# A change to a kernel

A Trainium2 kernel in raw Bass. Each change is traced through the code before it is run; then its result is given, and at the end why.

## The inputs

The reference program's inputs, by name, type and shape:

~~~text
L0_attn_x: float32 [4, 1024, 1024]
L0_attn_Wq: float32 [1024, 1024]
L0_attn_Wk: float32 [256, 1024]
L0_attn_Wv: float32 [256, 1024]
L0_attn_Wo: float32 [1024, 1024]
L0_ffn_in_gamma: float32 [1024]
L0_ffn_in_beta: float32 [1024]
L0_ffn_agg_w: float32 [1024, 1024]
L0_ffn_agg_b: float32 [1024]
L0_ffn_pn_gamma: float32 [1024]
L0_ffn_pn_beta: float32 [1024]
L0_ffn_d1_w: float32 [1024, 4096]
L0_ffn_d1_b: float32 [4096]
L0_ffn_d2_w: float32 [4096, 1024]
L0_ffn_d2_b: float32 [1024]
L0_ffn_bc_w: float32 [1024, 1024]
L0_ffn_bc_b: float32 [1024]
L0_ffn_gate_w: float32 [1024, 1024]
L0_ffn_gate_b: float32 [1024]
L0_ffn_out_gamma: float32 [1024]
L0_ffn_out_beta: float32 [1024]
~~~

## The kernel

This version passes the check below. Parts that the changes do not touch are left out, as marked.

~~~python
from contextlib import ExitStack
import concourse.bass as bass
from concourse import mybir
F32 = mybir.dt.float32
F32R = mybir.dt.float32r
ACT = mybir.ActivationFunctionType
ALU = mybir.AluOpType
AX = mybir.AxisListType
P = 128
B, T, C = 4, 1024, 1024
HEADS, KV, HS = 16, 4, 64
WINDOW, SINK = 512, 4
HID = 4096
KB = C // P
TB = T // P
HB = HID // P
BANK = 512
WB = WINDOW // P
PADDED = P + 4
WIDE = (WB + 1) * PADDED - 4
# ... lines 21 to 27 left out
GROUP = HEADS // KV
UNITS = KV * TB
PT_SLOTS = 6
# ... lines 31 to 46 left out
    for half in range(2):
        last = dve.bn_stats(st[0:rows, half, :], src[:, half * BANK:(half + 1) * BANK])
# ... lines 49 to 52 left out
def ln_rstd(pool, ln, n, mv, rstd, rows, eps, minus_half):
    pool.wait_ge(ln.var_done, n + 1)
    pool.tensor_tensor(rstd[0:rows, 1:2], mv[0:rows, 1:2], eps[0:rows, :], ALU.add).then_inc(ln.eps_added, 1)
# ... lines 56 to 58 left out
def ln_apply(dve, ln, n, dst, src, mv, rstd, rows):
    dve.wait_ge(ln.rstd_done, n + 1)
    return dve.tensor_scalar(dst, src, mv[0:rows, 0:1], rstd[0:rows, 0:1], ALU.subtract, ALU.mult)
def unit_of(s):
    return s // TB, s % TB
def head_of(g, pair, half):
    return GROUP * (g // 2 * 2 + half) + g % 2 * 2 + pair
def has_sink(qb):
    return qb > WB
def turns_of(qb):
    return blocks_of(qb) + has_sink(qb)
def turns_before(u):
    b, s = divmod(u, UNITS)
    whole = sum(turns_of(qb) for qb in range(TB))
    return (KV * b + s // TB) * whole + sum(turns_of(qb) for qb in range(s % TB))
def blocks_before(u):
    b, s = divmod(u, UNITS)
    whole = sum(blocks_of(qb) for qb in range(TB))
    return (KV * b + s // TB) * whole + sum(blocks_of(qb) for qb in range(s % TB))
def turn_two_ago(u, i):
    i -= 2
    while i < 0:
        u -= 1
        i += turns_of(u % TB)
    return u, i
def packed_before(u):
    return (TB - WB - 1) * (u // TB) + max(0, u % TB - WB - 1)
def unit_with_block(m):
    whole = sum(blocks_of(qb) for qb in range(TB))
# ... lines 88 to 92 left out
def attend(nc, shared, y_stored, WT, Y, BC, XS, x, gate_w, Wq, Wk, Wv, in_gamma, in_beta, agg_w, agg_b, pn_gamma, pn_beta, d1_w, d1_b, d2_w, d2_b,
           bc_w, bc_b):
    with ExitStack() as ctx:
        def sb(name, shape, dt=F32):
            return ctx.enter_context(nc.sbuf_tensor(name, shape, dt))
        def ps(name, cols):
            return ctx.enter_context(nc.psum_tensor(name, [P, cols], F32))
# ... lines 100 to 106 stand in the diff
        v = sb("v", [P, 3, TB, 2, HS])
        q = sb("q", [P, GROUP, T], F32R)
        q_hi, q_lo = q[:, 0:GROUP // 2, :], q[:, GROUP // 2:GROUP, :]
        probs = sb("probs", [P, 2 * GROUP, WIDTH])
        xn = [sb(f"xn{t}", [P, C])[:, :] for t in range(2)]
        pt = sb("pt", [P, PT_SLOTS, GROUP, P])
        mask = sb("mask", [P, WIDTH])
        mask4 = sb("mask4", [P, WIDE])
        neg_max, row_sum, inv_sum = (sb(n, [P, 2 * GROUP]) for n in ("neg_max", "row_sum", "inv_sum"))
        fold = sb("fold", [P, 2, B])
        st = [sb(f"st{s}", [P, 2, 6]) for s in range(2)]
        mv = [sb(f"mv{s}", [P, 2]) for s in range(2)]
        rstd = [sb(f"rstd{s}", [P, 2]) for s in range(2)]
# ... lines 120 to 136 stand in the diff
        probs_flat, pt_flat = probs[:, :, :].rearrange("p s n -> p (s n)"), pt[:, :, :, :].rearrange("p s h q -> p (s h q)")
        first_raw = [probs_flat[:, C * i:C * i + C] for i in range(5)]
        first_x = xn + [pt_flat[:, C * i:C * i + C] for i in range(3)]
        vec_rows = y[0][0:4 * KB + HB, 0:P]
        s_ps = [ps(f"s_ps{n}", 2 * BANK) for n in range(2)]
        t_ps = [ps(f"t_ps{n}", BANK) for n in range(2)]
        o_ps, j_ps = ps("o_ps", BANK), ps("j_ps", BANK)
        f_ps = o_ps
        f_cols = f_ps[:, 0:KB * B]
# ... lines 146 to 153 left out
        vec_turned, vec_ready = sem("vec_turned"), sem("vec_ready")
        fw_loaded = [sem(f"fw_loaded{s}") for s in range(2)]
        raw_gate_loaded = [sem(f"raw_gate{n}") for n in range(2)]
        gate_high, gate_split, ahead_loaded = sem("gate_high"), sem("gate_split"), sem("ahead_loaded")
        bc_stored, xs_stored = sem("bc_stored"), sem("xs_stored")
# ... lines 159 to 166 stand in the diff
        inv_ready, normed = sem("inv_ready"), sem("normed")
        turned, pt_ready, pv_done, y_ready = sem("turned"), sem("pt_ready"), sem("pv_done"), sem("y_ready")
        fw_used, rows_ready, f_turned = sem("fw_used"), sem("rows_ready"), sem("f_turned")
# ... lines 170 to 181 left out
        def fw_source(n):
# ... lines 183 to 187 left out
            if t < D1_TILES:
                return d1_view[t // KB, t % KB]
# ... lines 190 to 199 left out
        HIDDEN_AT = [{2 + KB: 0, 2 + D1_TILES: 1}] * (B - 1) + [{2 + KB: 0, D1_TILES - 1: 1}]
# ... lines 201 to 204 left out
        STEPS = 3 * KB
# ... lines 206 to 262 left out
        def weight_rows(t):
            if t < K0:
                return [Wq[bass.ts(head_of(t // 2, t % 2, half), HS), :] for half in range(2)]
            W, row = (Wk, t - K0) if t < V0 else (Wv, t - V0)
# ... lines 267 to 285 left out
        def v_parts(b, t):
            return v[:, 0:2 + b % 2:1 + b % 2, t, :, :]
# ... lines 288 to 291 left out
        with nc.Block() as block:
            @block.sync
            def _(sp):
# ... lines 295 to 302 left out
                def v_weights(slot):
                    sp.wait_ge(w_stored[slot], 16 * (KV + 1))
# ... lines 305 to 317 left out
                def load_raw(n):
# ... lines 319 to 323 left out
                    for half, rows_of in enumerate(weight_rows(t)):
                        sp.dma_start(raw_of(t)[bass.ts(half, HS), :], rows_of).then_inc(raw_loaded[n % 2], 16)
                def wait_made(*made):
                    sp.wait_ge(j_full, NUMBER[made] + 1)
                def store_y(u):
                    b, s = divmod(u, UNITS)
                    g, qb = unit_of(s)
# ... lines 331 to 342 left out
                def load_ahead():
                    wait_made("q", B - 1, 4 * KV - 1)
# ... lines 345 to 354 left out
                for n, vec in enumerate((in_gamma, in_beta, pn_gamma, pn_beta)):
                    sp.dma_start(vec_rows[KB * n:KB * n + KB, :], vec.rearrange("(k p) -> k p", p=P)).then_inc(small_loaded, 16)
                sp.dma_start(vec_rows[4 * KB:4 * KB + HB, :], d1_b.rearrange("(k p) -> k p", p=P)).then_inc(small_loaded, 16)
# ... lines 358 to 363 left out
                for i in (3, 4):
                    for half, rows_of in enumerate(weight_rows(FIRST[i])):
                        sp.dma_start(first_raw[i][bass.ts(half, HS), :], rows_of).then_inc(first_raw_loaded[i], 16)
# ... lines 367 to 440 left out
            def _(pool):
                pool.memset(ident[:, :], 0.0)
# ... lines 443 to 447 left out
                pool.affine_select(out=ident[:, :], in_=ident[:, :], compare_op=ALU.not_equal, fill=1.0,
                                   base=0, pattern=[[-1, P]], channel_multiplier=1).then_inc(ident_ready, 1)
                def build_masks():
# ... lines 451 to 453 left out
                    for m in (mask, mask4):
                        pool.memset(m[:, 0:WB * PADDED].rearrange("p (n c) -> p n c", c=PADDED)[:, :, P:PADDED], NEG)
                        pool.affine_select(out=m[:, 0:P], in_=m[:, 0:P], compare_op=ALU.is_ge, fill=NEG,
                                           base=-1, pattern=[[1, P]], channel_multiplier=-1)
                        pool.affine_select(out=m[:, WB * PADDED:WIDE], in_=m[:, WB * PADDED:WIDE], compare_op=ALU.is_ge, fill=NEG,
# ... lines 459 to 472 stand in the diff
                            pool.wait_ge(j_full, NUMBER["x", 0, 2 * (t - 5) + 1] + 1)
                        pool.dma_start(x_in(0, t), x[0, bass.ts(t, P), :]).then_inc(first_x_loaded[t % 5], 16)
                        return
# ... lines 476 to 488 left out
                def k_sinks(b, m):
                    pool.wait_ge(j_taken, NUMBER["k", b, 2 * m] + 1)
                    for k in (k_hi, k_lo):
                        last = pool.tensor_copy(k[:, m, :, P:PADDED],
                                                k[:, m, 0, 0:SINK].unsqueeze(1).to_broadcast([P, TB, SINK]))
                    last.then_inc(k_sink_ready, 1)
                def v_sinks(b):
# ... lines 496 to 511 stand in the diff
                        ln_rstd(pool, ln, FIRST_LNS[0], mv[0], rstd[0], B, eps_x, minus_half)
                    if t == 2:
                        ln_rstd(pool, ln, FIRST_LNS[1], mv[1], rstd[1], B, eps_ffn, minus_half)
# ... lines 515 to 519 left out
                for b in range(B):
                    for s in range(UNITS):
                        if s == 0 and b:
# ... lines 523 to 528 stand in the diff
                            if s == 27:
                                k_sinks(b + 1, 0)
                            if 0 <= s - TURN0 + 1 < TB:
# ... lines 532 to 534 left out
                        if has_sink(unit_of(s)[1]):
                            pack_sinks(UNITS * b + s)
            @block.scalar
            def _(act):
                def copy_rows(tiles):
                    act.wait_ge(fw_used, tiles)
                    act.activation(rows[:, :], f_ps[:, :], ACT.Copy).then_inc(rows_ready, 1)
                def take_high(kind, b, n):
# ... lines 543 to 545 left out
                    if kind == "w":
                        if b < K0:
                            act.wait_ge(w_stored[weight_slot(b)], 16)
                        dst, src = w[:, weight_slot(b), bass.ts(n, BANK)], bank
# ... lines 550 to 552 left out
                    elif kind == "v":
                        dst = v_parts(b, n)
                        src = bank[:, KV * HS:2 * KV * HS].rearrange("p (m g d) -> p m g d", m=2, g=2)
# ... lines 556 to 558 left out
                    else:
                        dst, src = q_hi[:, n % 2, bass.ts(n // 2 % 2, BANK)], bank
                    act.activation(dst, src, ACT.Copy).then_inc(j_hi, 1)
                def turned_high(u, item, half):
                    act.wait_ge(x_full, 2 * turned_no(item) + half + 1)
                    if item[0] == "w":
                        t = item[1]
                        act.wait_ge(w_stored[weight_slot(t)], 16 * stores_before(t))
                        dst, src = w[:, weight_slot(t), bass.ts(half, BANK)], x_bank(u, half)
# ... lines 568 to 573 left out
                    act.activation(dst, src, ACT.Copy).then_inc(x_high, 1)
                def take_turned(u, i):
                    bank = t_ps[(turns_before(u) + i) % 2]
                    m = blocks_before(u) + i
                    act.wait_ge(turned, turns_before(u) + i + 1)
                    if m >= PT_SLOTS:
                        act.wait_ge(pv_done, unit_with_block(m - PT_SLOTS) + 1)
                    act.activation(pt[:, m % PT_SLOTS, :, :], bank[:, :].rearrange("p (h q) -> p h q", q=P), ACT.Copy
                                   ).then_inc(pt_ready, 1)
                def exponentials(b, s, head):
                    _, qb = unit_of(s)
                    u = UNITS * b + s
                    width = width_of(qb)
                    slot = GROUP * (u % 2) + head
                    act.wait_ge(masked, GROUP * u + head + 1)
                    act.activation(probs[:, slot, 0:width], probs[:, slot, 0:width], ACT.Exp,
                                   bias=neg_max[:, slot:slot + 1], scale=-1.0,
                                   accum_out=row_sum[:, slot:slot + 1]).then_inc(exp_done, 1)
                def step(b, s):
# ... lines 593 to 615 left out
                    if b == B - 1:
                        for k in GATE_AT.get(s, ()):
                            act.wait_ge(j_full, NUMBER["q", B - 1, 4 * KV - 1] + 1)
                            act.wait_ge(xs_stored, 32 * TB * B)
                            act.wait_ge(raw_gate_loaded[k % 2], 16 * (k // 2) + 16)
                            act.activation(x_hi[:, k, :], xn[k % 2], ACT.Copy).then_inc(gate_high, 1)
                    if HIDDEN_AT[b].get(s) == 1:
                        act.wait_ge(hid_ready, 2 * b + 2)
                        act.activation(cols_view, h_pre[:, :, :], ACT.Gelu).then_inc(gelu_done, 1)
                for i in range(3):
                    act.dma_start(first_raw[i], (Wv[0:P, :], Wv[P:2 * P, :], Wk[0:P, :])[i]
                                  ).then_inc(first_raw_loaded[i], 16)
# ... lines 628 to 651 left out
                for i in range(WB + 1):
                    take_turned(UNITS * B - 1, i)
            @block.tensor
            def _(pe):
                pe.wait_ge(ident_ready, 1)
                pe.wait_ge(fold_ready, 1)
                def turn_rows(n):
# ... lines 659 to 661 left out
                    for k in range(KB):
                        last = pe.matmul(f_cols[:, B * k:B * k + B], small_rows[0:64, bass.ts(k, P)],
                                         ident[0:64, COLS:COLS + B], start=True, stop=True)
# ... lines 665 to 688 left out
                def turn(b, n):
                    t, half = divmod(n, 2)
                    wait_bank(("x", b, n))
                    pe.wait_ge(xn_ready, TB * b + t + 1)
# ... lines 693 to 709 left out
                def turn_later(u, item):
# ... lines 711 to 714 left out
                    else:
                        _, b, t = item
                        src = x_in(b, t)
                        pe.wait_ge(xn_ready, TB * b + t + 1)
                    for half in range(2):
                        wait_taken(*turn_two_ago(u - 1, min(turns_of((u - 1) % TB), 2) + half))
# ... lines 721 to 731 left out
                def v_proj(b, t):
# ... lines 733 to 736 left out
                    if t == 0 and b:
                        for slot in range(2):
                            pe.wait_ge(w_loaded[slot], 16 * (KV + 1) * (b - 1) + 16)
# ... lines 740 to 746 left out
                def proj(kind, b, n, a, z):
                    slot, ch = (n % 2, n // 2 % 2) if kind == "q" else (2, n % 2)
                    if a == 0:
# ... lines 750 to 756 left out
                        elif kind == "q":
                            pe.wait_ge(w_loaded[slot], 16 * (KV + 1) * (b - 1) + 16 * (n // 4) + 32)
# ... lines 759 to 772 left out
                def scores(b, s, pair):
                    g, qb = unit_of(s)
                    u = UNITS * b + s
                    n = blocks_of(qb)
# ... lines 777 to 784 left out
                    if s % TB == 1 and g % 2 == 0 and pair == 0:
                        pe.wait_ge(k_sink_ready, 2 * b + g // 2 + 1)
                    if u or pair:
                        pe.wait_ge(masked, GROUP * u + 2 * pair)
                    first, width = (qb - n + 1) * PADDED, width_of(qb)
                    parts = 1 if width <= BANK else 2
                    width //= parts
                    for part in range(parts):
                        for m, (qs, k) in enumerate(((q_hi, k_hi), (q_hi, k_lo), (q_lo, k_hi))):
                            for head in range(2):
                                h = slice(HS * head, HS * head + HS)
                                last = pe.matmul(s_ps[head][:, BANK * part:BANK * part + width],
                                                 qs[h, pair, bass.ts(qb, P)],
                                                 k[h, g // 2, :, :].rearrange("p t c -> p (t c)")[
                                                     :, first + width * part:first + width * part + width],
                                                 start=m == 0, stop=m == 2)
                    last.then_inc(scores_ready, 2)
                def wait_taken(u, i):
                    if i < blocks_of(u % TB):
                        pe.wait_ge(pt_ready, blocks_before(u) + i + 1)
                    else:
                        pe.wait_ge(sinks_out, packed_before(u) + 1)
                def turn_probs(u, i):
                    qb = u % TB
                    if i == 0:
                        pe.wait_ge(normed, GROUP * u + GROUP)
                    if turns_before(u) + i >= 2:
                        wait_taken(*(turn_two_ago(u, i)))
                    for step_no in (u, u + 1):
                        item = turned_in(*divmod(step_no, UNITS))
                        if item and (step_no == u or i >= 2):
                            pe.wait_ge(x_taken, 2 * turned_no(item) + 2)
# ... lines 817 to 823 stand in the diff
                        last = pe.transpose(t_ps[(turns_before(u) + i) % 2][:, bass.ts(head, P)],
                                            probs[:, GROUP * (u % 2) + head, PADDED * i:PADDED * i + P], ident[:, :])
                    last.then_inc(turned, 1)
                def values(u):
                    b, s = divmod(u, UNITS)
                    g, qb = unit_of(s)
                    n, m = blocks_of(qb), g // 2
# ... lines 831 to 843 left out
                        pe.wait_ge(thought_ready, 4 + 2 * B)
                    if last_step and b + 1 < B:
                        pe.wait_ge(thought_ready, 4 + 2 * b)
# ... lines 847 to 863 stand in the diff
                    pe.wait_ge(y_ready, UNITS * b + s - 1)
                    spread = ident[:, :].rearrange("p (j n) -> p j n", n=COLS)[:, :, 0:B]
                    for i in range(4):
                        last = pe.matmul(f_ps[:, 4 * B * i:4 * B * i + 4 * B], rows[:, bass.ts(i, P)], spread,
                                         start=True, stop=True)
                    last.then_inc(hid_turned, 1)
                def ffn_step(b, s):
# ... lines 871 to 874 left out
                    for t in TILES_AT[b][s]:
                        n = AGG_TILES + STEP_TILES * b + t
                        first, last = t == TILES_AT[b][s][0], t == TILES_AT[b][s][-1]
                        if t < D1_TILES:
                            if t == 0:
                                pe.wait_ge(cols_ready, 2 + b)
                            k = t % KB
# ... lines 882 to 889 left out
                def step(b, s):
                    u = UNITS * b + s
                    turns = turns_of((u - 1) % TB) if u else 0
# ... lines 893 to 896 left out
                    def fill(i):
# ... lines 898 to 924 left out
                    fill(3)
                turn_weights(0)
                turn_weights(1)
                for t in range(TB + 1):
# ... lines 929 to 933 left out
                    if t == 3:
                        pe.wait_ge(vec_ready, 1)
# ... lines 936 to 957 left out
                for i in range(WB + 2):
# ... lines 959 to 961 left out
            def _(dve):
                dve.memset(small_rows[:, :], 0.0).then_inc(rows_zeroed, 1)
                dve.wait_ge(ident_ready, 1)
                for ch in range(2):
# ... lines 966 to 971 stand in the diff
                        last = dve.tensor_scalar(cols_view[:, k, :], f_cols[:, B * k:B * k + B],
                                                 affine[:, gamma, k:k + 1], affine[:, gamma + 1, k:k + 1],
                                                 ALU.mult, ALU.add)
                    last.then_inc(cols_ready, 1)
                def add_rows(n, dst, carry):
                    dve.wait_ge(folded, n + 1)
                    for ch in range(2):
                        part = bass.ts(ch, BANK)
                        out = dst[:, part] if carry is None else rows[COLS * ch:COLS * ch + B, :]
                        last = dve.tensor_tensor(out, f_ps[COLS * ch:COLS * ch + B, :], bias_rows[:, part], ALU.add)
                        if carry is None:
                            last.then_inc(thought_ready, 1)
                    if carry is not None:
                        last.then_inc(biased, 1)
                        dve.wait_ge(biased, n)
                        for ch in range(2):
                            part = bass.ts(ch, BANK)
                            dve.tensor_tensor(dst[:, part], carry[:, part], rows[COLS * ch:COLS * ch + B, :],
                                              ALU.add).then_inc(thought_ready, 1)
# ... lines 991 to 996 left out
                def normalise(b, t):
                    ln_apply(dve, ln, x_ln(b, t), x_in(b, t), x_in(b, t), mv[t % 2], rstd[t % 2], P
                             ).then_inc(xn_ready, 1)
                def take_low(kind, b, n):
# ... lines 1001 to 1003 left out
                    if kind == "v":
                        dst = v_parts(b, n)
                        dve.tensor_tensor(dst, bank[:, 0:KV * HS].rearrange("p (m g d) -> p m g d", m=2, g=2), dst,
                                          ALU.add).then_inc(j_taken, 1)
                        return
                    if kind == "w":
                        if b < K0:
                            dve.wait_ge(w_stored[weight_slot(b)], 16)
                        dst, hi = w[:, weight_slot(b), C + BANK * n:C + BANK * n + BANK], w[:, weight_slot(b), bass.ts(n, BANK)]
# ... lines 1013 to 1024 left out
                    dve.tensor_tensor(dst, src, hi.bitcast(F32), ALU.subtract).then_inc(j_taken, 1)
                def turned_low(u, item, half):
                    dve.wait_ge(x_high, 2 * turned_no(item) + half + 1)
                    if item[0] == "w":
# ... lines 1029 to 1031 left out
                        src, hi = x_bank(u, half), w[:, weight_slot(t), bass.ts(half, BANK)]
                    else:
# ... lines 1034 to 1036 left out
                        at = (slice(None), slice(4 * half, 4 * half + 4), bass.ts(t, P))
                        dst, src, hi = x_lo[at], x_bank(u, half).rearrange("p (k n) -> p k n", n=P), x_hi[at]
                    dve.tensor_tensor(dst, src, hi.bitcast(F32), ALU.subtract).then_inc(x_taken, 1)
                def mask_scores(b, s, head):
                    _, qb = unit_of(s)
                    u = UNITS * b + s
                    width = width_of(qb)
                    parts = 1 if width <= BANK else 2
                    m = mask4[:, 0:width] if qb == WB else mask[:, WIDE - blocks_of(qb) * PADDED + SINK:][:, 0:width]
                    slot = GROUP * (u % 2) + head
                    if u == 0 and head == 0:
                        dve.wait_ge(masks_ready, 4)
                    dve.wait_ge(scores_ready, GROUP * u + head + 1)
                    dve.tensor_tensor_reduce(out=probs[:, slot, 0:width].rearrange("p (a n) -> p a n", a=parts),
                                             in0=s_ps[head % 2][:, :].rearrange("p (a n) -> p a n", n=BANK)[
                                                 :, 0:parts, 0:width // parts],
                                             in1=m.rearrange("p (a n) -> p a n", a=parts),
                                             scale=-SCALE, scalar=-NEG, op0=ALU.add, op1=ALU.min,
                                             accum_out=neg_max[:, slot:slot + 1]).then_inc(masked, 1)
                def invert(b, s, pair):
                    u = UNITS * b + s
                    part = slice(GROUP * (u % 2) + 2 * pair, GROUP * (u % 2) + 2 * pair + 2)
                    dve.wait_ge(exp_done, GROUP * u + 2 * pair + 2)
                    dve.reciprocal(inv_sum[:, part], row_sum[:, part]).then_inc(inv_ready, 1)
                def divide(b, s, head):
                    _, qb = unit_of(s)
                    u = UNITS * b + s
                    width = width_of(qb)
                    slot = GROUP * (u % 2) + head
                    if head % 2 == 0:
                        dve.wait_ge(inv_ready, 2 * u + head // 2 + 1)
                    dve.tensor_scalar(probs[:, slot, 0:width], probs[:, slot, 0:width], inv_sum[:, slot:slot + 1], None,
                                      ALU.mult).then_inc(normed, 1)
                def take_y(u):
                    dve.wait_ge(pv_done, u + 1)
                    if u >= 2:
                        dve.wait_ge(y_stored[u % 2], 32 * (u // 2))
# ... lines 1074 to 1087 stand in the diff
                    dve.wait_ge(hid_turned, 2 * b + half + 1)
                    if b == 0 and half == 0:
# ... lines 1090 to 1096 stand in the diff
                    dve.wait_ge(fw_used, AGG_TILES + STEP_TILES * b + n + 1)
                    if sums_before(b, s):
                        dve.wait_ge(summed, sums_before(b, s))
                    if TILES_AT[b][s][0] in group:
                        if TILES_AT[b][s][0] in (0, STEP_TILES):
                            dve.wait_ge(folded, 1 + b + (TILES_AT[b][s][0] == STEP_TILES))
                        last = dve.tensor_copy(rows[:, :], f_ps[:, :])
                    else:
                        last = dve.tensor_tensor(rows[:, :], f_ps[:, :], rows[:, :], ALU.add)
                    last.then_inc(summed, 1)
                    if n in (KB - 1, D1_TILES - 1, STEP_TILES - 1, STEP_TILES + AGG_TILES - 1):
# ... lines 1108 to 1116 left out
                def step(b, s):
# ... lines 1118 to 1139 left out
                    if b == B - 1 and s == TURN_AT:
                        dve.wait_ge(f_turned, 2 + B)
                        dve.tensor_copy(cols_view[:, 0:KB, :], f_cols.rearrange("p (k b) -> p k b", b=B)
# ... lines 1143 to 1161 left out
                    if u and has_sink((u - 1) % TB):
# ... lines 1163 to 1166 left out
                    if ahead is not None:
                        normalise(b + 1, ahead)
                    if b and s == 0:
                        apply_thought(b)
                    take_place(2)
                    take_place(3)
                    if b == B - 1:
                        for k in GATE_AT.get(s, ()):
                            dve.wait_ge(gate_high, k + 1)
                            dve.tensor_tensor(x_lo[:, k, :], xn[k % 2], x_hi[:, k, :].bitcast(F32),
                                              ALU.subtract).then_inc(gate_split, 1)
                def first_thought(n):
# ... lines 1179 to 1185 left out
                for t in range(TB + 1):
# ... lines 1187 to 1199 left out
                        take_low("x", 0, 2 * t - 2)
                        take_low("x", 0, 2 * t - 1)
                    if t == 1:
# ... lines 1203 to 1211 stand in the diff
                        stats(0, t + 1)
                    if t >= 2:
                        take_low("v", 0, t - 2)
# ... lines 1215 to 1217 left out
                    if t == 3:
                        dve.wait_ge(vec_ready, 1)
# ... lines 1220 to 1240 left out
def finish(nc, shared, y_stored, Wo, Y, BC, XS, x, gate_b, out_gamma, out_beta, out):
    TILES = B * TB
    with ExitStack() as ctx:
        def sb(name, shape, dt=F32):
            return ctx.enter_context(nc.sbuf_tensor(name, shape, dt))
        def ps(name):
            return ctx.enter_context(nc.psum_tensor(name, [P, C], F32))
        def sem(name):
            return ctx.enter_context(nc.semaphore(name))
        wo = sb("wo", [P, O_TILES, 2, KB, P], F32R)
        g_hi, g_lo, operands, ident, _ = shared
        gate_bias, gamma, beta, bc = (sb(n, [P, C]) for n in ("gate_bias", "gamma", "beta", "bc"))
        xt = [sb(f"b_x{s}", [P, C]) for s in range(2)]
# ... lines 1254 to 1265 left out
        raw = [yt[1], a, res, xn[1], gamma, beta]
# ... lines 1267 to 1277 left out
        xn_ready = sem("b_xn_ready")
# ... lines 1279 to 1294 left out
        GROUP = TB // 2
# ... lines 1296 to 1307 left out
        with nc.Block() as block:
            @block.sync
            def _(sp):
                def load_split(t, s):
                    for part, xs in enumerate((x_hi, x_lo)):
                        sp.dma_start(xs[s][:, :, :].rearrange("p k n -> p (k n)").bitcast(F32),
                                     xs_rows[bass.ds(2 * P * t + P * part, P), :]).then_inc(xs_loaded[s], 16)
                start_counted(sp, stored, *xs_loaded, *xs_loaded, dma=True)
                sp.dma_start(xt[0][:, :], x_flat[0:P, :]).then_inc(x_loaded[0], 16)
                for n in range(O_TILES):
                    if n >= RAW:
                        sp.wait_ge(w_lo_ready, n - RAW + 1)
                    sp.dma_start(raw[n % RAW][:, :], Wo[bass.ts(n, P), :]).then_inc(raw_loaded[n % RAW], 16)
                    if n == 3:
                        for k in range(2):
                            sp.wait_ge(y_stored[k], 16 * B * KV * TB)
# ... lines 1324 to 1331 left out
                def load_bc(group):
                    if not isinstance(group, int) or group:
                        sp.wait_ge(mixed, after(GROUP * group))
# ... lines 1335 to 1361 left out
            def _(act):
                for n in range(O_TILES):
                    act.wait_ge(wo_turned, n + 1)
                    act.activation(wo_flat(n, 0), wo_ps(n)[:, :], ACT.Copy).then_inc(w_hi_ready, 1)
                def hi_part(dst, src, ready):
                    act.activation(dst[:, :, :].rearrange("p k n -> p (k n)"), src[:, :], ACT.Copy).then_inc(ready, 1)
# ... lines 1368 to 1419 left out
            def _(dve):
                start_counted(dve, res_ready, gated, y_lo_ready, mixed, z_ready)
                def apply_input(n, s):
                    ln_apply(dve, ln, n, xn[s][:, :], xt[s][:, :], mv[s], rstd[s], P).then_inc(xn_ready, 1)
# ... lines 1424 to 1426 left out
                for n in range(O_TILES):
                    dve.wait_ge(w_hi_ready, n + 1)
                    dve.tensor_tensor(wo_flat(n, 1), wo_ps(n)[:, :], wo_flat(n, 0).bitcast(F32),
                                      ALU.subtract).then_inc(w_lo_ready, 1)
                def lo_part(dst, src, hi, hi_ready, n, ready):
                    dve.wait_ge(hi_ready, n)
                    dve.tensor_tensor(dst[:, :, :].rearrange("p k n -> p (k n)"), src[:, :],
                                      hi[:, :, :].rearrange("p k n -> p (k n)").bitcast(F32),
                                      ALU.subtract).then_inc(ready, 1)
                lo_part(y_lo, yt[0], y_hi, y_hi_ready, 1, y_lo_ready)
                dve.wait_ge(vec_loaded, 16 * 3)
                def body(t, s, pair, group):
                    dve.wait_ge(res_ready, after(t))
                    dve.wait_ge(gate_done, t + 1)
                    dve.tensor_tensor(a[:, :], gate_ps[s][:, :], gate_bias[:, :], ALU.add).then_inc(z_ready, 1)
# ... lines 1442 to 1452 left out
                    dve.tensor_tensor(a[:, :], a[:, :], xn[s][:, :], ALU.add).then_inc(added, 1)
# ... lines 1454 to 1459 left out
                    dve.tensor_tensor(a[:, :], a[:, :], beta[:, :], ALU.add).then_inc(shifted, 1)
# ... lines 1461 to 1468 left out
                    dve.tensor_tensor(res[:, :], a[:, :], xt[s][:, :], ALU.add).then_inc(res_ready, 1)
                tiles(dve, body)
def program(nc, x, Wq, Wk, Wv, Wo, in_gamma, in_beta, agg_w, agg_b, pn_gamma, pn_beta, d1_w, d1_b, d2_w, d2_b,
# ... lines 1472 to 1476 left out
    with ExitStack() as ctx:
        shared = [ctx.enter_context(nc.sbuf_tensor(name, shape, F32R))
                  for name, shape in (("x_hi", [P, KB, T]), ("x_lo", [P, KB, T]), ("w", [P, 3, 2 * C]))]
        shared.append(ctx.enter_context(nc.sbuf_tensor("ident", [P, P], F32)))
        shared.append([ctx.enter_context(nc.sbuf_tensor(f"y{n}", [P, 2 * P], F32)) for n in range(2)])
# ... lines 1482 to 1508 left out
~~~

## The check

Each version is built for the chip and then run in the instruction-level simulator with its race detector on. The run must end, and the outputs must be finite and agree with the reference within bounds. A version can fail by a data race, a semaphore race, a deadlock, NaN or inf, wrong values, a read of memory that it has not written, or a refusal by the build. The simulator fills memory that was never written with NaN and refuses most reads of bytes that still belong to an earlier tile. The race detector takes semaphore waits and drains, with what follows from them, as order. Queue order serves between TensorE's matmuls and transposes, except in the row-tile case below; on another engine it does not order a compute instruction's write after an earlier compute instruction's read, whatever the distance. It also counts as data races, when nothing orders them, two engines on one PSUM bank and 32-partition quadrant, reads included; two matmuls from different row tiles of one tiling mode into one bank and quadrant; and two Pool instructions in which different Q7 cores both read or both write the same 16 partitions, the cores being counted from each operand's start partition. A wait on an engine's compute instruction covers its earlier compute instructions. Most reads of SBUF or PSUM bytes last written under another tensor's name are refused, padding included.

## Change 1, to the kernel above

~~~diff
--- before.py
+++ after.py
@@ -100,7 +100,7 @@
         def sem(name):
             return ctx.enter_context(nc.semaphore(name))
         WIDTH = WIDE + SINK
-        SINKS = GROUP * SINK
+        SINKS = 3 * GROUP * SINK
         x_hi, x_lo, w, ident, y = shared
         k_hi = sb("k_hi", [P, K_TILES, TB, PADDED], F32R)
         k_lo = sb("k_lo", [P, K_TILES, TB, PADDED], F32R)
@@ -120,17 +120,19 @@
         eps_x, eps_ffn, minus_half = sb("eps_x", [P, 1]), sb("eps_ffn", [P, 1]), sb("minus_half", [P, 1])
         fw = [sb(f"fw{s}", [P, 4 * BANK]) for s in range(2)]
         rows = sb("rows", [P, BANK])
-        small_rows = sb("small_rows", [P, C + KV * HS])
+        small_rows = sb("small_rows", [P, C + 2 * P])
         thought = small_rows[0:B, 0:C]
         t_rows = small_rows[COLS:COLS + B, 0:C]
         bias_rows = small_rows[64:64 + B, 0:C]
-        pt_sink = [small_rows[96:96 + SINKS, BANK * n:BANK * n + BANK].rearrange("p (h q) -> p h q", h=GROUP)
-                   for n in range(2)]
-        v_sink = small_rows[96:96 + SINKS, C:C + KV * HS].rearrange("p (g d) -> p g d", d=HS)
-        own_head = sb("own_head", [SINKS, GROUP])
-        sink_cols = [sb(f"sink_cols{n}", [P, GROUP, SINK]) for n in range(2)]
+        sink_rows = slice(64, 64 + SINKS)
+        low_rows = slice(96, 96 + GROUP * SINK)
+        v_raw = small_rows[:, C:C + 2 * P].rearrange("p (m n) -> p m n", m=2)
+        v_sink = sb("v_sink", [P, 2, P], F32R)
+        pt_sink = sb("pt_sink", [P, 2, P], F32R)
+        own_pair = sb("own_pair", [SINKS, 2])
+        sink_cols = [sb(f"sink_cols{n}", [P, 3, GROUP, SINK], F32R) for n in range(2)]
         affine = sb("affine", [P, 4, KB])
-        d1_bias_rows = sb("d1_bias_rows", [P, HB, B])
+        d1_bias = sb("d1_bias", [P, HB])
         h_pre = sb("h_pre", [P, HB, B])
         cols = sb("cols", [P, HB * B + COLS - B])
         cols_view = cols[:, 0:HB * B].rearrange("p (k b) -> p k b", b=B)
@@ -159,8 +161,10 @@
         filled, masks_ready, ident_ready, fold_ready = (sem("filled"), sem("masks_ready"), sem("ident_ready"),
                                                         sem("fold_ready"))
         ln = LayerNormStats(sem("ln_stats"), sem("ln_var"), sem("ln_rstd"), sem("ln_eps"), sem("ln_wait_over"))
-        xn_ready, k_sink_ready, v_sink_ready = sem("xn_ready"), sem("k_sink_r"), sem("v_sink_r")
-        own_ready, sinks_packed, sinks_out = sem("own_ready"), sem("sinks_packed"), sem("sinks_out")
+        xn_ready, k_sink_ready = sem("xn_ready"), sem("k_sink_r")
+        v_sink_loaded, v_sink_high, v_sink_ready = sem("v_sink_l"), sem("v_sink_h"), sem("v_sink_r")
+        own_ready, sinks_high, sinks_packed, sinks_out = (sem("own_ready"), sem("sinks_high"), sem("sinks_packed"),
+                                                          sem("sinks_out"))
         j_full, j_hi, j_taken = sem("j_full"), sem("j_hi"), sem("j_taken")
         x_full, x_high, x_taken = sem("x_full"), sem("x_high"), sem("x_taken")
         scores_ready, masked, exp_done = sem("scores_ready"), sem("masked"), sem("exp_done")
@@ -459,14 +463,6 @@
                                            base=0, pattern=[[-1, P]], channel_multiplier=1).then_inc(masks_ready, 1)
                     pool.wait_ge(masks_ready, 3)
                     pool.memset(mask4[:, 0:SINK], 0.0).then_inc(masks_ready, 1)
-                    pool.memset(own_head[:, :], 1.0).then_inc(own_ready, 1)
-                    pool.wait_ge(own_ready, 1)
-                    pool.affine_select(out=own_head[:, :], in_=own_head[:, :], compare_op=ALU.is_ge, fill=0.0,
-                                       base=0, pattern=[[-SINK, GROUP]], channel_multiplier=1).then_inc(own_ready, 1)
-                    pool.wait_ge(own_ready, 2)
-                    pool.affine_select(out=own_head[:, :], in_=own_head[:, :], compare_op=ALU.is_ge, fill=0.0,
-                                       base=SINK - 1, pattern=[[SINK, GROUP]], channel_multiplier=-1
-                                       ).then_inc(own_ready, 1)
                 def load_x(b, t):
                     if b == 0:
                         if t >= 5:
@@ -496,16 +492,29 @@
                     pool.wait_ge(j_taken, NUMBER["v", b, 0] + 1)
                     if b:
                         pool.wait_ge(pv_done, UNITS * b)
-                    for head in range(GROUP):
-                        pool.dma_start(v_sink[SINK * head:SINK * head + SINK, :, :].rearrange("p (m g) d -> p m g d", g=2),
-                                       v_parts(b, 0)[0:SINK]).then_inc(v_sink_ready, 16)
+                        pool.wait_ge(v_sink_ready, b)
+                    for part in range(3):
+                        for head in range(GROUP):
+                            row, half = 64 + GROUP * SINK * part + SINK * head, head % 2
+                            pool.dma_start(v_raw[row:row + SINK, :, HS * half:HS * half + HS],
+                                           v_parts(b, 0)[0:SINK, :, half, :]).then_inc(v_sink_loaded, 16)
+                def split_v_sinks(b):
+                    pool.wait_ge(v_sink_loaded, 16 * 3 * GROUP * (b + 1))
+                    pool.tensor_copy(v_sink[sink_rows, :, :], v_raw[sink_rows, :, :]).then_inc(v_sink_high, 1)
+                    pool.wait_ge(v_sink_high, b + 1)
+                    pool.tensor_tensor(v_sink[low_rows, :, :], v_raw[low_rows, :, :], v_sink[low_rows, :, :].bitcast(F32),
+                                       ALU.subtract).then_inc(v_sink_ready, 1)
                 def pack_sinks(u):
                     slots = slice(GROUP * (u % 2), GROUP * (u % 2) + GROUP)
                     pool.wait_ge(normed, GROUP * u + GROUP)
                     if u >= 2:
                         pool.wait_ge(turned, turns_before(u - 1))
-                    pool.tensor_copy(sink_cols[u % 2][:, :, :], probs[:, slots, WIDE:WIDE + SINK]
-                                     ).then_inc(sinks_packed, 1)
+                    raw, cols_of = probs[:, slots, WIDE:WIDE + SINK], sink_cols[u % 2]
+                    pool.tensor_copy(cols_of[:, 0:3:2, :, :], raw.unsqueeze(1).to_broadcast([P, 2, GROUP, SINK])
+                                     ).then_inc(sinks_high, 1)
+                    pool.wait_ge(sinks_high, packed_before(u) + 1)
+                    pool.tensor_tensor(cols_of[:, 1, :, :], raw, cols_of[:, 0, :, :].bitcast(F32), ALU.subtract
+                                       ).then_inc(sinks_packed, 1)
                 for t in range(TB):
                     x_rstd(0, t)
                     if t == 1:
@@ -523,6 +532,8 @@
                             thought_rstd(b)
                         if s == 2:
                             v_sinks(b)
+                        if s == 4:
+                            split_v_sinks(b)
                         if s == 8:
                             k_sinks(b, 1)
                         if b + 1 < B:
@@ -817,7 +828,7 @@
                     if i == blocks_of(qb):
                         pe.wait_ge(sinks_packed, packed_before(u) + 1)
                         pe.transpose(t_ps[(turns_before(u) + i) % 2][0:SINKS, 0:P],
-                                     sink_cols[u % 2][:, :, :].rearrange("p h k -> p (h k)"), ident[:, :]
+                                     sink_cols[u % 2][:, :, :, :].rearrange("p m h k -> p (m h k)").bitcast(F32), ident[:, :]
                                      ).then_inc(turned, 1)
                         return
                     for head in range(GROUP):
@@ -847,17 +858,18 @@
                     if s == 0:
                         pe.wait_ge(cols_ready, 2 + b)
                     if s == WB + 1:
-                        pe.wait_ge(v_sink_ready, 16 * GROUP * (b + 1))
-                    for i in range(turns_of(qb)):
+                        pe.wait_ge(v_sink_ready, b + 1)
+                    for i in range(n):
                         wait_taken(u, i)
                         for half in range(2):
-                            if i < n:
-                                lhs = v[:, m * (1 + b % 2), qb - n + 1 + i, half, :]
-                                rhs = pt[:, (blocks_before(u) + i) % PT_SLOTS, :, :]
-                            else:
-                                lhs, rhs = v_sink[:, 2 * m + half, :], pt_sink[u % 2]
-                            last = pe.matmul(o_ps[HS * half:HS * half + HS, 0:2 * P], lhs, rhs[:, half::2, :],
-                                             start=i == 0, stop=i == turns_of(qb) - 1)
+                            last = pe.matmul(o_ps[HS * half:HS * half + HS, 0:2 * P],
+                                             v[:, m * (1 + b % 2), qb - n + 1 + i, half, :],
+                                             pt[:, (blocks_before(u) + i) % PT_SLOTS, half::2, :],
+                                             start=i == 0, stop=i == n - 1 and not has_sink(qb))
+                    if has_sink(qb):
+                        wait_taken(u, n)
+                        last = pe.matmul(o_ps[:, 0:2 * P], v_sink[sink_rows, m, :],
+                                         pt_sink[sink_rows, :, :].rearrange("p a q -> p (a q)"), start=False, stop=True)
                     last.then_inc(pv_done, 1)
                 def turn_hidden(b, s, half):
                     pe.wait_ge(rows_ready, 1 + 3 * b + half + 1)
@@ -966,6 +978,8 @@
                     last = dve.tensor_reduce(
                         fold[:, ch, :], ident[:, :].rearrange("p (k c n) -> p c n k", k=2, c=2)[:, ch, 0:B, :], AX.X, ALU.add)
                 last.then_inc(fold_ready, 1)
+                dve.tensor_reduce(own_pair[:, :], ident[0:SINKS, 0:SINKS].rearrange("p (c a n) -> p a c n", c=3, a=2),
+                                  AX.XY, ALU.add).then_inc(own_ready, 1)
                 def scale_cols(gamma, n):
                     dve.wait_ge(f_turned, n + 1)
                     for k in range(KB):
@@ -1074,14 +1088,13 @@
                     dve.tensor_copy(y[u % 2][:, :], o_ps[:, 0:2 * P]).then_inc(y_ready, 1)
                 def take_sinks(u):
                     n = turns_before(u) + blocks_of(u % TB)
+                    dve.wait_ge(turned, n + 1)
+                    dve.wait_ge(pv_done, u)
                     if u == WB + 1:
-                        dve.wait_ge(own_ready, 3)
-                    dve.wait_ge(turned, n + 1)
-                    if u >= 2:
-                        dve.wait_ge(pv_done, u - 1)
-                    dve.tensor_tensor(pt_sink[u % 2],
-                                      t_ps[n % 2][0:SINKS, 0:P].unsqueeze(1).to_broadcast([SINKS, GROUP, P]),
-                                      own_head[:, :].unsqueeze(2).to_broadcast([SINKS, GROUP, P]),
+                        dve.wait_ge(own_ready, 1)
+                    dve.tensor_tensor(pt_sink[sink_rows, :, :],
+                                      t_ps[n % 2][0:SINKS, 0:P].unsqueeze(1).to_broadcast([SINKS, 2, P]),
+                                      own_pair[:, :].unsqueeze(2).to_broadcast([SINKS, 2, P]),
                                       ALU.mult).then_inc(sinks_out, 1)
                 def add_hidden(b, half):
                     n = 16 * half
@@ -1090,7 +1103,8 @@
                         dve.wait_ge(vec_ready, 1)
                     dve.tensor_tensor(h_pre[:, n:n + 16, :].rearrange("p (j i) r -> p j i r", i=4),
                                       f_ps[:, 0:16 * B].rearrange("p (i j r) -> p j i r", j=4, r=B),
-                                      d1_bias_rows[:, n:n + 16, :].rearrange("p (j i) r -> p j i r", i=4),
+                                      d1_bias[:, n:n + 16].rearrange("p (j i) -> p j i", i=4).unsqueeze(3)
+                                      .to_broadcast([P, 4, 4, B]),
                                       ALU.add).then_inc(hid_ready, 1)
                 def add_sums(b, s):
                     n, group = TILES_AT[b][s][-1], (0, KB, D1_TILES, STEP_TILES)
@@ -1203,9 +1217,7 @@
                         apply_first(0, thought, last_normed)
                         dve.wait_ge(vec_turned, 1)
                         dve.tensor_copy(affine[:, :, :].rearrange("p n k -> p (n k)"), f_ps[:, 0:4 * KB])
-                        for row in range(B):
-                            last = dve.tensor_copy(d1_bias_rows[:, :, row], f_ps[:, 4 * KB:4 * KB + HB])
-                        last.then_inc(vec_ready, 1)
+                        dve.tensor_copy(d1_bias[:, :], f_ps[:, 4 * KB:4 * KB + HB]).then_inc(vec_ready, 1)
                     if t == 2:
                         apply_first(1, t_rows, t_rows_ready)
                     if 1 <= t < TB - 1:
~~~

### Trace

1. The diff in order.
- `SINKS` goes from 16 to 48.
- `small_rows` keeps 1280 columns. `v_raw` is its columns 1024..1279.
- `v_sink` and `pt_sink` become own F32R tensors. `own_pair` is new, `sink_cols` grows to three copies, and `d1_bias` loses its batch axis.
- Semaphores `v_sink_loaded`, `v_sink_high` and `sinks_high` are new.
- Pool: the `own_head` build goes. `v_sinks` makes 12 DMAs, `split_v_sinks` runs at s=4, and `pack_sinks` has two instructions.
- PE: the sink transpose has 48 rows, and one sink matmul over all of `o_ps[:, 0:2 * P]` replaces two.
- DVE: `own_pair` comes from `ident`, `take_sinks` waits `pv_done` u, `add_hidden` broadcasts the bias, and one copy fills `d1_bias`.

2. Space. Bytes per partition, with K_TILES 2 and COLS 32 inferred from uses:
- shared: 65536 + 24576 + 512 + 2048 = 92672
- k 16896, v 12288, q 16384, probs 8·660·4 = 21120, xn 8192, pt 12288, masks 5264: running total 185104
- small statistics 268: 185372
- fw 16384, rows 2048, small_rows 5120: 208924
- v_sink 1024, pt_sink 1024, own_pair 8, sink_cols 384: 211364
- affine 128, d1_bias 128, h_pre 512, cols 624: 212756

The Trainium skill's SBUF page leaves about 208 KiB, 212992 bytes, after the DMA scratch. That gives 236 bytes of slack. The old `d1_bias_rows` would have added 384 and passed the limit, so the shrink fits this sum. Rounding each tensor up to 32 bytes would add 268 and exceed it by 32. The printed lines do not show the allocator's rounding, so this stays a residual risk.

3. Does the three-part product hold? Parts 0, 1, 2 are rows 64..79, 80..95, 96..111. `cols_of[:, 0:3:2]` holds the rounded probability in parts 0 and 2, and `cols_of[:, 1]` the remainder. `v_sink` is rounded v in parts 0 and 1, and `v_raw - v_sink` in `low_rows` 96..111. The products are hi·hi, lo·hi and hi·lo. Only lo·lo is missing, which is small.

4. Head selection. Row = 64+16·part+4·head+k. The DMA writes columns 64·(head%2) onward, and the other 64 columns stay zero from `dve.memset(small_rows[:, :], 0.0)`. Output partition half is therefore head%2, matching `half::2`. `own_pair` uses column 16c+8a+n, so row p sets a=(p%16)//8=head//2. Row 5 is head 1, pair 0; row 13 is head 3, pair 1; row 47 is head 3, pair 1. `pt_sink[row, a, q]` flattens to a·128+q, the same column order as the block matmuls.

5. Is anything read unwritten? The copy reads `v_raw[sink_rows]`, zeroed or loaded in every column. `v_sinks(0)` waits `j_taken`, raised by DVE after its memset. The sink matmul reads only rows 64..111 of both operands, which `split_v_sinks` and `take_sinks` fill under those names. `own_pair` is filled for all 48 rows after `ident_ready`.

6. PSUM accumulation. The last block matmul has `stop=i == n - 1 and not has_sink(qb)`. Halves 0 and 1 with `start` cleared and set the bits in all four quadrants for columns 0..255. The 128-partition matmul with `start=False` adds there. Its operands are both F32R, K=48 from partition 64, a 64-row tile; `scores` already uses F32R from partition 64.

7. Different row tiles in one bank? `turn_rows` uses `small_rows[0:64]` into `f_cols`, the same bank as `o_ps`: row tile 0, 64 rows, 128 columns. The new matmul is row tile 64 of that mode. From `turn_rows` to sink: `f_turned`, then DVE's `cols_ready`, which PE awaits at s=0, and for the last `turn_rows(1 + B)` in step `TURN_AT`. From sink to a later `turn_rows`: `take_y` must read the bank after `pv_done` before it may be overwritten. `turn_hidden` shows the form with `y_ready`; `turn_rows`' own waits are left out. The block matmuls are 128-row tiles, another mode.

8. Does the tighter `dve.wait_ge(pv_done, u)` deadlock? At u=6 the sink turn is i=5. PE first waits for turn 3, thus `pt_ready` of block m=blocks_before(6)+3. ACT waits there for block m-6, which lies in unit 5, so `pv_done` is 6. Hence `turned` n+1 already implies `pv_done` u, and the wait adds nothing to the cycle graph. The single `pt_sink` is thereby free of the matmul of u-1. The next turn in its `t_ps` bank waits `sinks_out`.

9. `pack_sinks` values. For u=5 `packed_before` is 0, so it waits 1; for u=6, 2; for u=7, 3; for u=13, 4. One `sinks_high` increment comes with each. The copy at u overwrites what the subtraction at u-2 read: `turned` at `turns_before(u - 1)` includes that unit's transpose, itself behind `sinks_packed`. At u=13 the previous user of the buffer is u=7, likewise behind its transpose.

10. `v_sinks(b)` and the split. The loaded count is 192, 384, 576, 768, full totals each time, and the next DMAs start after `v_sink_ready` reaches b. `pv_done` at 32b frees `v_sink` from PE. PE's wait for b+1 at s=5 stands before batch b+1's rewrite of v, and implies the DMA reads ended. Pool reaches s=4 before `pack_sinks` at s=5, so nothing loops.

11. Q7 cores. The copy starts at 64, so its core 2 serves 96..111; the subtraction starts at 96, so core 0 does. Both read `v_raw` and both write `v_sink` there. `pool.wait_ge(v_sink_high, b + 1)` orders them, and the next batch's copy is behind `v_sink_ready`. Neighbours: `pack_sinks` at s=5 starts at partition 0, so its core 6 touches 96..111 of `probs` and `sink_cols`, with only `normed` and `turned` awaited. Nothing orders that after the subtraction. The bytes are different, so this is a race only if the rule counts partitions rather than memory. That remains open.

12. Operand rules. The bias broadcast is three free dimensions, (j,i,r). The Pool copy is (2,4,4). DVE takes one PSUM input and one SBUF input. Pool touches no PSUM. `d1_bias` index n+4j+i equals the old one, and `vec_ready` on the last copy covers the affine copy.

13. Weighing. The riskiest new access is Pool's split of partitions 96..111 across two cores, closed by `v_sink_high` and `v_sink_ready`. Among what remains are the unordered neighbour with disjoint bytes and the 236-byte space margin. Neither is shown to fail, so the forecast is a pass with moderate doubt.

Verdict before the run: it passes the check (chance of passing: 64 in 100).

### Result

The version was refused by the build.

~~~text
AssertionError: ran out of SBUF while allocating tensor cols (dt.float32[128, 156]); need 624B, have 448B (base=228896, top=229344)
  line 1517, in kernel: program(nc, *args)
  line 1495, in program: attend(nc, shared, y_stored, WT, Y, BC, XS, x, gate_w, Wq, Wk, Wv, in_gamma, in_beta, agg_w, agg_b, pn_gamma, pn_beta, d1_w, d1_b, d2_w, d2_b,
  line 137, in attend: cols = sb("cols", [P, HB * B + COLS - B])
  line 97, in sb: return ctx.enter_context(nc.sbuf_tensor(name, shape, dt))
~~~

## Trying a fix

The message says `cols` needs 624 bytes and 448 remain between base 228896 and top 229344: short by 176, or 192 if rounded to 32. Change 1 adds `v_sink` and `pt_sink` (1024 each) and 256 in `sink_cols`; shrinking `d1_bias_rows` returns only 384. Step 2 counted 212132 bytes before `cols`; with 16384 of scratch and 252 of rounding this is 228768, which leaves the other 128 unexplained. A repair must free 192 bytes. `st`, `mv`, `rstd`, the three constants and `own_pair` occupy 384 bytes rounded but contain 148, so one tensor of 160 frees 224 without new reuse of bytes. Separately, step 11 leaves Pool's split unordered against neighbours on other Q7 cores; the check counts partitions, so waits must enclose it.

~~~diff
--- before.py
+++ after.py
@@ -115,8 +115,9 @@
         neg_max, row_sum, inv_sum = (sb(n, [P, 2 * GROUP]) for n in ("neg_max", "row_sum", "inv_sum"))
         fold = sb("fold", [P, 2, B])
-        st = [sb(f"st{s}", [P, 2, 6]) for s in range(2)]
-        mv = [sb(f"mv{s}", [P, 2]) for s in range(2)]
-        rstd = [sb(f"rstd{s}", [P, 2]) for s in range(2)]
-        eps_x, eps_ffn, minus_half = sb("eps_x", [P, 1]), sb("eps_ffn", [P, 1]), sb("minus_half", [P, 1])
+        stat_all = sb("stat_all", [P, 37])
+        st = [stat_all[:, 12 * s:12 * s + 12].rearrange("p (h n) -> p h n", h=2) for s in range(2)]
+        mv = [stat_all[:, 24 + 2 * s:26 + 2 * s] for s in range(2)]
+        rstd = [stat_all[:, 28 + 2 * s:30 + 2 * s] for s in range(2)]
+        eps_x, eps_ffn, minus_half = (stat_all[:, n:n + 1] for n in (32, 33, 34))
         fw = [sb(f"fw{s}", [P, 4 * BANK]) for s in range(2)]
         rows = sb("rows", [P, BANK])
@@ -130,5 +131,5 @@
         v_sink = sb("v_sink", [P, 2, P], F32R)
         pt_sink = sb("pt_sink", [P, 2, P], F32R)
-        own_pair = sb("own_pair", [SINKS, 2])
+        own_pair = stat_all[0:SINKS, 35:37]
         sink_cols = [sb(f"sink_cols{n}", [P, 3, GROUP, SINK], F32R) for n in range(2)]
         affine = sb("affine", [P, 4, KB])
@@ -500,4 +501,5 @@
                                            v_parts(b, 0)[0:SINK, :, half, :]).then_inc(v_sink_loaded, 16)
                 def split_v_sinks(b):
+                    pool.wait_ge(k_sink_ready, 2 * b + 1)
                     pool.wait_ge(v_sink_loaded, 16 * 3 * GROUP * (b + 1))
                     pool.tensor_copy(v_sink[sink_rows, :, :], v_raw[sink_rows, :, :]).then_inc(v_sink_high, 1)
@@ -505,4 +507,5 @@
                     pool.tensor_tensor(v_sink[low_rows, :, :], v_raw[low_rows, :, :], v_sink[low_rows, :, :].bitcast(F32),
                                        ALU.subtract).then_inc(v_sink_ready, 1)
+                    pool.wait_ge(v_sink_ready, b + 1)
                 def pack_sinks(u):
                     slots = slice(GROUP * (u % 2), GROUP * (u % 2) + GROUP)
~~~

With 32-byte rounding `cols` finds 672 bytes and takes at most 640. The views keep shapes and element offsets disjoint, so existing waits suffice. The added Pool waits concern increments already issued by Pool, so they should not close a cycle. Risks are a left-out use that needs a tensor handle rather than a view, a later allocation above 32 bytes, and a numerical or race fault in the new sink path, never yet simulated. Chance of passing: 72 in 100.

The patched version passed the check.

The run confirms that packing the small tensors makes room, and so that sizes are rounded; the patched version was not run on a chip. It cures the shortage and keeps the double `sink_cols`. That "waits must enclose" Pool's split was tested by no run: the two waits may be more order than needed, giving up some freedom on Pool. What holds the other 128 bytes was tested by no run. A single `sink_cols` would free 192 bytes as well, but would need its waits changed.

## Why change 1 failed

Each tensor of the kernel takes its own room in every partition, rounded up to 32 bytes. That follows from the run: packing small tensors leaves their data as it was and frees only rounding, yet it let the build finish. A unit of 16 bytes would have freed only 64 of the 176 bytes lacking, and the base in the message, 228896, is a multiple of 32 but not of 64.

Against the passing kernel the change adds a net 1912 bytes as shaped, or 1920 as rounded, all of it allocated before `cols`. The passing kernel lacked that growth, so it had room for `cols`.

On a chip. The build refuses this version, so no program exists and nothing reaches a chip.

The trace in hindsight. Step 2 went wrong, although it came close. Its raw sum of 212756 is right for the printed shapes, and it even found that rounding to 32 bytes exceeds 212992 by 32. It then called this "a residual risk", and step 13 said that the margin was not "shown to fail".

It assumed exact packing, left-out lines that allocate nothing and the whole of the 208 KiB. In fact the top lies 32 below 229376, and the printed shapes leave 128 bytes below `cols` unexplained even when rounded. Many small tensors (`mv`, `rstd`, the `eps` group, `own_pair`) against 236 bytes of slack should have tipped the forecast to a refusal.

Step 11 left open a Pool overlap on partitions 96..111. The check's wording counts 16-partition groups, so it deserved more weight. No run tested the split without the added waits, so whether the overlap would have failed stays open.

To carry over. When a change adds or enlarges SBUF tensors in a kernel within a few hundred bytes of the limit, sum every tensor with its size rounded to 32 bytes as well as raw. If only the raw sum fits, forecast a refusal rather than a pass. If lines are left out, leave room for what they may allocate.
